# Earlier global maximum of the target scores: the last two tiles' scores projected straight on TensorE, with the hand-off around it reordered on all engines

A Trainium2 kernel in raw Bass, reviewed for correctness before it was run.

## The reference

~~~python
import numpy as np
import jax
import jax.numpy as jnp
def _softmax(x, axis=-1):
    return jax.nn.softmax(x, axis=axis)
def _gelu(x):
    return jax.nn.gelu(x, approximate=True)
def _silu(x):
    return jax.nn.silu(x)
def _sigmoid(x):
    return jax.nn.sigmoid(x)
def _layernorm(x, axis=-1, eps=1e-05):
    m = jnp.mean(x, axis=axis, keepdims=True)
    v = jnp.var(x, axis=axis, keepdims=True)
    return (x - m) / jnp.sqrt(v + eps)
def _scatter_add(tgt, idx, src, axis=0):
    return tgt.at[idx].add(src)
def _segment_sum(src, seg, n):
    return jax.ops.segment_sum(src, seg, n)
kernel_name = 'mk_adj_preln_d1_adj_r2_539ac5'
def setup_inputs(seed: int=0):
    np.random.seed(seed)
    _w = jnp.asarray
    def _rec_inputs():
        import jax
        import jax.numpy as jnp
        _gk = jax.random.key(seed)
        x = -0.0002928 + 1 * jax.random.normal(jax.random.fold_in(_gk, 1), (4096, 256), jnp.float32)
        _a = jax.random.bernoulli(jax.random.fold_in(_gk, 2), 0.00390625, (4096, 4096))
        adj = _a.astype(jnp.int32)
        return (x, adj)
    x, adj = _rec_inputs()
    def _L0_gnn_setup():
        import jax, jax.numpy as jnp
        import numpy as np
        N = 4096
        IN_F = 256
        OUT_F = 256
        ALPHA = 0.2
        NEG_INF = -9000000000000000.0
        key = jax.random.key(seed)
        k1, k2, k3, k4, k5 = jax.random.split(key, 5)
        x = jax.random.normal(k1, (N, IN_F), dtype=jnp.float32)
        adj = jax.random.randint(k2, (N, N), 0, 2, dtype=jnp.int32)
        W = jax.random.normal(k3, (OUT_F, IN_F), dtype=jnp.float32) / np.sqrt(IN_F)
        a1 = jax.random.normal(k4, (OUT_F,), dtype=jnp.float32) / np.sqrt(2 * OUT_F)
        a2 = jax.random.normal(k5, (OUT_F,), dtype=jnp.float32) / np.sqrt(2 * OUT_F)
        return {'x': x, 'adj': adj, 'W': W, 'a1': a1, 'a2': a2}
    _L0_gnn_all = _L0_gnn_setup()
    _L0_gnn_in = {k: v for k, v in _L0_gnn_all.items() if k in ('W', 'a1', 'a2')}
    del _L0_gnn_all
    return {'x': x, 'adj': adj, 'L0_gnn_W': _L0_gnn_in['W'], 'L0_gnn_a1': _L0_gnn_in['a1'], 'L0_gnn_a2': _L0_gnn_in['a2']}
def reference(x, adj, L0_gnn_W, L0_gnn_a1, L0_gnn_a2):
    import jax
    import jax.numpy as jnp
    def _L0_gnn_ref(x, adj, W, a1, a2):
        import jax, jax.numpy as jnp
        import numpy as np
        N = 4096
        IN_F = 256
        OUT_F = 256
        ALPHA = 0.2
        NEG_INF = -9000000000000000.0
        h = x @ W.T
        src = h @ a1
        dst = h @ a2
        e = jax.nn.leaky_relu(src[:, None] + dst[None, :], negative_slope=ALPHA)
        e = jnp.where(adj == 0, jnp.float32(NEG_INF), e)
        attention = jax.nn.softmax(e, axis=1)
        h_prime = attention @ h
        return h_prime
    h = jnp.maximum(_layernorm(x, axis=-1), 0.0)
    x = x + _L0_gnn_ref(h, adj, L0_gnn_W, L0_gnn_a1, L0_gnn_a2)
    return x
_drawn_inputs = setup_inputs
def setup_inputs(seed=0):
    import zlib
    import numpy as np
    out = dict(_drawn_inputs(seed))
    spreads = {}
    factors = {'L0_gnn_a1': 4.192}
    for name, (base, spread) in spreads.items():
        noise = np.random.default_rng([zlib.crc32(name.encode()), seed]).standard_normal(out[name].shape)
        drawn = base * np.exp(spread * noise) if base else spread * noise
        out[name] = jnp.asarray(drawn.astype(out[name].dtype))
    for name, factor in factors.items():
        out[name] = (out[name] * factor).astype(out[name].dtype)
    return out
~~~

## The kernel before

This version passed the check below.

Parts that the change does not touch are left out, as marked.

~~~python
import concourse.bass as bass
from concourse import mybir
from contextlib import ExitStack
import math
def gat_layer(nc, x, adj, adj_t, w, w_t, a1, a2, out):
    fp32, fp16, u32 = mybir.dt.float32, mybir.dt.float16, mybir.dt.uint32
    ALU, ACT, AX = mybir.AluOpType, mybir.ActivationFunctionType, mybir.AxisListType
    P = 128
    N, F = x.shape
    T = N // P
    KC = F // P
    FW = F + 2
    FD = F + 1
    EPS = 1e-5
    W_PARTS = (slice(0, F), slice(F, FW))
    RB = 8
    NG = T // RB
    WG = RB * P
    HALF = RB // 2
    U = 8
    Q = T // U
    R = 4
    AHEAD = 2
    BUSY_START, BUSY_SUMS, BUSY_SPLIT, BUSY_FIRST = 5, 1, 1, 1
    XB = 4
    CT = 512 // P
    CW = CT * P
    FIRST_PARTS = ((0, 2), (2, 4), (4, 8))
    X_CHUNKS = [(0, 2), (2, 4)] + [(a, a + XB) for a in range(XB, T, XB)]
    BATCHES = [(a, a + 2) for a in range(0, 2 * XB, 2)] + [(a, a + XB) for a in range(2 * XB, T, XB)]
    BATCH_OF = {t: m for m, (a, b) in enumerate(BATCHES) for t in range(a, b)}
    BY_VECTOR = [0, 2]
    BY_SCALAR = [1, 3] + list(range(4, T, 2))
    BY_GPSIMD = list(range(5, T, 2))
    EARLY_V = U
    RN = 8
    HN_UP = 2.0 ** 11
    W_UP = 2.0 ** 15
    P_UP = 2.0 ** 15
    H_DOWN = 2.0 ** -15
    ONE_UP = 2.0 ** 14
    DEN_LOW = 2.0 ** -6 * P_UP * ONE_UP
    DEN_TINY = 1e-30
    NEG_INF = -9e15
    SLOPE = 0.2
    GC = 4
    H_UP = HN_UP * W_UP * H_DOWN
    NORM_TINY = 1e-36
    ctx = ExitStack()
    with ctx:
        def sb(name, shape, dt=fp32):
            return ctx.enter_context(nc.sbuf_tensor(name, shape, dt))
        def sem(name):
            return ctx.enter_context(nc.semaphore(name))
        x_sb = sb("x_sb", [P, T, F])
        h_sb = sb("h_sb", [P, T, FW])
        v_sb = sb("v_sb", [P, T, 2, F + 2], fp16)
        c_row = sb("c_row", [P, N])
        adj_sb = sb("adj_sb", [P, R, WG], u32)
        p_sb = sb("p_sb", [P, R, WG])
        p_hi = sb("p_hi", [P, R, WG], fp16)
        p_lo = sb("p_lo", [P, R, WG], fp16)
        rows_sb = sb("rows_sb", [P, RB, FD])
        ident = sb("ident", [P, P])
        ones = sb("ones", [P, P])
        w_nat = sb("w_nat", [P, KC, F])
        w_f = sb("w_f", [P, KC, FW])
        w_hi = sb("w_hi", [P, KC, FW], fp16)
        w_lo = sb("w_lo", [P, KC, FW], fp16)
        a_rows = sb("a_rows", [2 * KC, P])
        a_sb = sb("a_sb", [P, 2, KC])
        squares = sb("squares", [P, KC, F])
        squares_a = sb("squares_a", [P, 2 * KC])
        sumsq = sb("sumsq", [P, 2])
        norms = sb("norms", [P, 2])
        w_scale = sb("w_scale", [P, 2])
        wa_scale = sb("wa_scale", [P, 1])
        wa_norm = sb("wa_norm", [P, 1])
        norm_tiny = sb("norm_tiny", [P, 1])
        w1_hi = sb("w1_hi", [P, KC, P], fp16)
        w1_lo = sb("w1_lo", [P, KC, P], fp16)
        exp_scale = sb("exp_scale", [P, 5])
        exp_bias = sb("exp_bias", [P, 1])
        den_scale = sb("den_scale", [P, 1])
        stats = sb("stats", [P, T, nc.vector.BN_STATS_DIM])
        moments = sb("moments", [P, T, 2])
        eps_sb = sb("eps_sb", [P, 1])
        std = sb("std", [P, T])
        rstd = sb("rstd", [P, T])
        shift = sb("shift", [P, T])
        hn_sb = sb("hn_sb", [P, RN, F])
        hnt_hi = sb("hnt_hi", [P, KC, R * P], fp16)
        hnt_lo = sb("hnt_lo", [P, KC, R * P], fp16)
        first_hi = sb("first_hi", [P, KC, WG], fp16)
        first_lo = sb("first_lo", [P, KC, WG], fp16)
        d_most = sb("d_most", [P, 1])
        d_lowest = sb("d_lowest", [P, 4])
        gp_args = sb("gp_args", [P, 2, T])
        gp = sb("gp", [P, 2, T])
        g_col = gp[:, 0, :]
        p_scale = gp[:, 1, :]
        c_blocks = sb("c_blocks", [P, T])
        table_ready = sb("table_ready", [P, 1])
        c_col = sb("c_col", [P, T])
        warm = sb("warm", [P, 1])
        den = sb("den", [P, T])
        inv_den = sb("inv_den", [P, T])
        c_turned = sb("c_turned", [T, P])
        den_least = sb("den_least", [P, 1])
        den_low = sb("den_low", [P, 1])
        den_is_low = sb("den_is_low", [P, 1])
        plain_needed = sb("plain_needed", [1, 1], mybir.dt.int32)
# ... lines 113 to 118 left out
        c_flat = nc.dram_tensor("c_flat", [T, P], fp32, kind="Internal").ap()
        ps = ctx.enter_context(nc.psum_tensor("ps", [P, 8, 512], fp32))
        bank_w, bank_n, bank_d, bank_s = 0, 1, 0, 2
        bank_h = 6
        banks_t = (4, 5, 1)
        TB = len(banks_t)
        a_turned = ps[:, bank_h + 1, 0:2 * KC]
        wa_in_psum = ps[:, bank_w, 0:2 * KC].rearrange("p (c n) -> p c n", c=KC)
        x_loaded = [sem(f"x_loaded{m}") for m in range(len(X_CHUNKS))]
        a_loaded = sem("a_loaded")
        a_all_turned = sem("a_all_turned")
# ... lines 130 to 132 left out
        pool_step = sem("pool_step")
        scales_ready = sem("scales_ready")
        w_nat_loaded = sem("w_nat_loaded")
        w_t_loaded = sem("w_t_loaded")
# ... lines 137 to 153 left out
        shift_ready = sem("shift_ready")
        hn_vector_ready = sem("hn_vector_ready")
        hn_scalar_ready = sem("hn_scalar_ready")
        hn_gpsimd_ready = sem("hn_gpsimd_ready")
        hn_turned = sem("hn_turned")
        hnt_hi_ready = sem("hnt_hi_ready")
        hnt_lo_ready = sem("hnt_lo_ready")
        h_done = sem("h_done")
        h_kept = sem("h_kept")
        d_part_ready = sem("d_part_ready")
        d_turned = sem("d_turned")
        c_bias_ready = sem("c_bias_ready")
        gp_args_ready = sem("gp_args_ready")
        d_step = sem("d_step")
        v_hi_early = sem("v_hi_early")
        last_but_one_kept = sem("last_but_one_kept")
        c_exp_ready = sem("c_exp_ready")
        c_col_ready = sem("c_col_ready")
        s_spread = sem("s_spread")
        gp_ready = sem("gp_ready")
        v_hi_ready = sem("v_hi_ready")
        v_lo_ready = sem("v_lo_ready")
        v_ones_ready = sem("v_ones_ready")
        weights_ready = sem("weights_ready")
        p_hi_ready = sem("p_hi_ready")
        p_lo_ready = sem("p_lo_ready")
        slot_free = sem("slot_free")
        rows_done = sem("rows_done")
        rows_kept = sem("rows_kept")
        den_ready = sem("den_ready")
        inv_den_ready = sem("inv_den_ready")
# ... lines 185 to 218 left out
        edges = adj_t.bitcast(u32)
        def turned(part, t):
            ring, first = (hnt_hi, first_hi) if part == "hi" else (hnt_lo, first_lo)
            return first[:, :, t * P:(t + 1) * P] if t < RB else ring[:, :, t % R * P:(t % R + 1) * P]
# ... lines 223 to 226 left out
        def _(sp):
# ... lines 228 to 245 left out
            for g in range(1, NG):
                load_c(g)
                if 1 + g < Q:
                    load_tiles(0, 1 + g, False)
            with sp.Fori(1, NG) as g:
                with sp.Fori(0, Q) as q:
                    load_tiles(g, q, False)
            for k in range(RB):
                sp.wait_ge(out_ready, (NG - 1) * RB + k + 1)
# ... lines 255 to 258 left out
            with sp.If(needed > 0):
# ... lines 260 to 264 left out
                with sp.Fori(0, T) as b:
# ... lines 266 to 269 left out
                    sp.sem_inc(blocks_finished, 1)
        @block.gpsimd
        def _(pool):
            nc.gpsimd.memset(ones[:], 1.0).then_inc(consts_ready, 1)
            nc.gpsimd.memset(eps_sb[:], EPS / HN_UP ** 2).then_inc(consts_ready, 1)
            pool.wait_ge(consts_ready, 2)
            nc.gpsimd.affine_select(out=ident[:], in_=ones[:], compare_op=ALU.is_equal, fill=0.0,
                                    base=0, pattern=[[-1, P]], channel_multiplier=1).then_inc(consts_ready, 1)
            nc.gpsimd.memset(norm_tiny[:], NORM_TINY).then_inc(norm_tiny_ready, 1)
            pool.sem_inc(rows_free, RB)
            nc.gpsimd.memset(v_sb[:, :, 0, F:FD], ONE_UP).then_inc(v_ones_ready, 1)
            for t in BY_GPSIMD:
                pool.wait_ge(shift_ready, BATCH_OF[t] + 1)
                if t >= RN:
                    pool.wait_ge(hn_turned, t - RN + 1)
                nc.gpsimd.tensor_scalar(hn_sb[:, t % RN, :], x_sb[:, t, :], moments[:, t, 0:1], rstd[:, t:t + 1],
                                        ALU.subtract, ALU.mult).then_inc(hn_gpsimd_ready, 1)
                if t == BY_GPSIMD[0]:
                    pool.wait_ge(w_hi_ready, 2)
                    nc.gpsimd.tensor_copy(w1_hi[:], w_hi[:, :, F:F + 1].to_broadcast([P, KC, P])).then_inc(w1_ready, 1)
                if t == BY_GPSIMD[1]:
                    pool.wait_ge(w_lo_ready, 2)
                    nc.gpsimd.tensor_copy(w1_lo[:], w_lo[:, :, F:F + 1].to_broadcast([P, KC, P])).then_inc(w1_ready, 1)
                if t == BY_GPSIMD[2]:
                    pool.wait_ge(norms_ready, 1)
                    nc.gpsimd.tensor_scalar(wa_norm[:], norms[:, 0:1], norms[:, 1:2], W_UP ** 2, ALU.mult, ALU.mult)\
                        .then_inc(pool_step, 1)
                    pool.wait_ge(pool_step, 1)
                    for n, factor in enumerate((-0.8, 0.8, 0.2, -0.2, -0.8 * H_DOWN)):
                        nc.gpsimd.tensor_scalar(exp_scale[:, n:n + 1], wa_norm[:], factor / H_UP, None, ALU.mult)\
                            .then_inc(scales_ready, 1)
                    pool.wait_ge(w_scale_ready, 1)
                    nc.gpsimd.tensor_scalar(den_scale[:], w_scale[:, 0:1], H_UP / ONE_UP / W_UP, None, ALU.mult)\
                        .then_inc(scales_ready, 1)
                    nc.gpsimd.tensor_scalar(den_low[:], w_scale[:, 0:1], DEN_LOW * H_UP / ONE_UP / W_UP, None, ALU.mult)\
                        .then_inc(scales_ready, 1)
            pool.wait_ge(c_blocks_ready, 1)
            for b in range(P // T):
                pool.dma_start(c_flat[:, b * T:(b + 1) * T], c_blocks[b * T:(b + 1) * T, :]).then_inc(c_flat_stored, 16)
# ... lines 309 to 317 left out
        def _(act):
# ... lines 319 to 323 left out
            def keep_h(t):
                act.wait_ge(h_done, t + 1)
                nc.scalar.activation(h_sb[:, t, :], ps[:, bank_h + t % 2, 0:FW], ACT.Copy, scale=H_DOWN)\
                    .then_inc(h_kept, 1)
            def normalise(t):
                act.wait_ge(shift_ready, BATCH_OF[t] + 1)
# ... lines 330 to 336 left out
            def split_hn_hi(t):
                act.wait_ge(hn_turned, t + 1)
                if t >= R:
                    act.wait_ge(h_done, t - R + 1)
                nc.scalar.activation(turned("hi", t), in_chunks(banks_t[t % TB]), ACT.Relu).then_inc(hnt_hi_ready, 1)
            act.wait_ge(consts_ready, 2)
# ... lines 343 to 354 left out
            act.wait_ge(w_scale_ready, 1)
            nc.scalar.activation(w_hi[:, :, 0:F], w_f[:, :, 0:F], ACT.Copy, scale=w_scale[:, 0:1]).then_inc(w_hi_ready, 1)
            std_of(1)
            act.wait_ge(wa_done, 1)
            act.wait_ge(wa_scale_ready, 1)
            nc.scalar.activation(w_hi[:, :, F:FW], wa_in_psum, ACT.Copy, scale=wa_scale[:, 0:1]).then_inc(w_hi_ready, 1)
            normalise(1)
            split_hn_hi(0)
# ... lines 363 to 432 left out
            split_hn_hi(26)
            normalise(28)
            keep_h(24)
            split_hn_hi(27)
            keep_h(25)
            normalise(30)
            split_hn_hi(28)
            keep_h(26)
            keep_h(27)
            split_hn_hi(29)
            split_hn_hi(30)
            keep_h(28)
            split_hn_hi(31)
            keep_h(29)
            nc.scalar.activation(table_ready[:], eps_sb[:], ACT.Exp)
            act.wait_ge(d_part_ready, 1)
            keep_h(T - 1)
            def values_hi(t):
                nc.scalar.activation(v_sb[:, bass.ds(t, 1), 0, 0:F], h_sb[:, bass.ds(t, 1), 0:F], ACT.Copy)\
                    .then_inc(v_hi_ready, 1)
            def exp_c(m):
                k0, k1 = FIRST_PARTS[m]
                bank, column = bank_s + k0 // CT, k0 % CT * P
                act.wait_ge(s_spread, k0 // CT + 1)
                nc.scalar.activation(c_row[:, k0 * P:k1 * P], ps[:, bank, column:column + (k1 - k0) * P], ACT.Exp,
                                     bias=exp_bias[:, 0:1], scale=exp_scale[:, 4:5]).then_inc(c_exp_ready, 1)
            def first_hi_part(m):
                k0, k1 = FIRST_PARTS[m]
                last = m == len(FIRST_PARTS) - 1
                if last:
                    act.wait_ge(weights_ready, 1)
                else:
                    act.wait_ge(part_weights_ready, m + 1)
                nc.scalar.activation(p_hi[:, 0, k0 * P:k1 * P], p_sb[:, 0, k0 * P:k1 * P], ACT.Copy, scale=p_scale[:, 0:1])\
                    .then_inc(p_hi_ready if last else part_hi_ready, 1)
            act.wait_ge(c_bias_ready, 1)
            exp_c(0)
            act.wait_ge(gp_args_ready, 1)
            nc.scalar.activation(gp[:], gp_args[:], ACT.Exp).then_inc(gp_ready, 1)
            exp_c(1)
            exp_c(2)
            act.wait_ge(gp_ready, 1)
            for m in range(len(FIRST_PARTS)):
                first_hi_part(m)
            act.wait_ge(h_kept, T - 1)
            act.wait_ge(last_but_one_kept, 1)
            nc.scalar.activation(c_col[:], h_sb[:, :, F], ACT.Exp, bias=exp_bias[:, 0:1], scale=exp_scale[:, 0:1])\
                .then_inc(c_col_ready, 1)
            def split_hi(u, t, n):
                act.wait_ge(weights_ready, n + (u + 1))
                act.wait_ge(slot_free, n + (u + 1))
                nc.scalar.activation(p_hi[:, u % R, :], p_sb[:, u % R, :], ACT.Copy, scale=p_scale[:, bass.ds(t, 1)])\
                    .then_inc(p_hi_ready, 1)
            def keep_rows(g):
                for k in range(RB):
                    act.wait_ge(rows_free, g * RB + (k + 1))
                    act.wait_ge(rows_done, g * RB + (k + 1))
                    nc.scalar.activation(rows_sb[:, k, :], ps[:, k, 0:FD], ACT.Copy).then_inc(rows_kept, 1)
                act.sem_inc(slot_free, 1)
            def tiles_group0(q, first, last):
                for u in range(U):
                    if u == U - 1 and not last or not first and u < U - 1:
                        values_hi(q * U + (u + 1))
                    if not (first and u == 0):
                        split_hi(u, q * U + u, q * U)
            tiles_group0(0, True, False)
            with act.Fori(1, Q - 1) as q:
                tiles_group0(q, False, False)
            tiles_group0(Q - 1, False, True)
            def tiles_later(g, ahead):
                for u in range(U):
# ... lines 504 to 514 left out
            with act.If(needed > 0):
                act.wait_ge(d_col_turned, 1)
                nc.scalar.activation(c_turned[:], ps[0:T, 0, 0:P], ACT.Copy).then_inc(d_row_kept, 1)
                with act.Fori(0, T) as b:
                    act.wait_ge(scores_ready, b + 1)
                    nc.scalar.activation(scores, scores, ACT.Exp, bias=row_max[:, 1:2], accum_out=row_sum[:])\
                        .then_inc(exp_ready, 1)
        @block.vector
        def _(dve):
            steps = [0]
            def link(instruction):
                steps[0] += 1
                instruction.then_inc(dve_step, 1)
# ... lines 528 to 543 left out
            def split_hn_lo(t):
                dve.wait_ge(hnt_hi_ready, t + 1)
                nc.vector.scalar_tensor_tensor(out=turned("lo", t), in0=in_chunks(banks_t[t % TB]), scalar=0.0,
                                               in1=turned("hi", t), op0=ALU.max, op1=ALU.subtract)\
                    .then_inc(hnt_lo_ready, 1)
            def normalise(t):
                if t >= RN:
# ... lines 551 to 553 left out
            def value_hi(t):
                dve.wait_ge(h_kept, t + 1)
                nc.vector.tensor_copy(v_sb[:, t, 0, 0:F], h_sb[:, t, 0:F]).then_inc(v_hi_early, 1)
            def value_lo(t):
                dve.wait_ge(v_hi_early, t + 1)
# ... lines 559 to 580 left out
            nc.vector.scalar_tensor_tensor(out=w_lo[:, :, 0:F], in0=w_f[:, :, 0:F], scalar=w_scale[:, 0:1],
                                           in1=w_hi[:, :, 0:F], op0=ALU.mult, op1=ALU.subtract).then_inc(w_lo_ready, 1)
            dve.wait_ge(wa_scale_ready, 1)
            dve.wait_ge(w_hi_ready, 2)
            nc.vector.scalar_tensor_tensor(out=w_lo[:, :, F:FW], in0=wa_in_psum, scalar=wa_scale[:, 0:1],
                                           in1=w_hi[:, :, F:FW], op0=ALU.mult, op1=ALU.subtract).then_inc(w_lo_ready, 1)
            normalise(2)
            split_hn_lo(0)
# ... lines 589 to 680 left out
            gather(31)
            value_lo(1)
            rstd_of(9)
            split_hn_lo(25)
            value_lo(2)
            value_lo(3)
            value_hi(6)
            split_hn_lo(26)
            split_hn_lo(27)
            value_lo(4)
            split_hn_lo(28)
            value_lo(5)
            split_hn_lo(29)
            value_hi(7)
            split_hn_lo(30)
            value_lo(6)
            value_lo(7)
            dve.wait_ge(h_kept, T - 3)
            link(nc.vector.tensor_reduce(d_most[:], h_sb[:, 0:T - 3, F + 1], AX.X, ALU.max))
            dve.wait_ge(scales_ready, 7)
            link(nc.vector.tensor_scalar(d_lowest[:, 0:1], d_most[:], exp_scale[:, 0:1], None, ALU.mult))
            split_hn_lo(31)
            dve.wait_ge(h_kept, T - 2)
            nc.vector.scalar_tensor_tensor(out=d_lowest[:, 1:2], in0=h_sb[:, T - 3, F + 1:FW], scalar=exp_scale[:, 0:1],
                                           in1=d_lowest[:, 0:1], op0=ALU.mult, op1=ALU.min).then_inc(d_step, 1)
            dve.wait_ge(h_done, T - 1)
            dve.wait_ge(d_step, 1)
            nc.vector.scalar_tensor_tensor(out=d_lowest[:, 2:3], in0=ps[:, bank_h + (T - 2) % 2, F + 1:FW],
                                           scalar=exp_scale[:, 4:5], in1=d_lowest[:, 1:2],
                                           op0=ALU.mult, op1=ALU.min).then_inc(d_step, 1)
            nc.vector.tensor_scalar(h_sb[:, T - 2, :], ps[:, bank_h + (T - 2) % 2, 0:FW], H_DOWN, None, ALU.mult)\
                .then_inc(last_but_one_kept, 1)
            dve.wait_ge(h_done, T)
            dve.wait_ge(d_step, 2)
            nc.vector.scalar_tensor_tensor(out=d_lowest[:, 3:4], in0=ps[:, bank_h + (T - 1) % 2, F + 1:FW],
                                           scalar=exp_scale[:, 4:5], in1=d_lowest[:, 2:3],
                                           op0=ALU.mult, op1=ALU.min).then_inc(d_part_ready, 1)
            dve.wait_ge(d_turned, 1)
            nc.vector.tensor_reduce(exp_bias[:], ps[:, bank_d, 0:P], AX.X, ALU.min).then_inc(c_bias_ready, 1)
            dve.wait_ge(c_bias_ready, 1)
            dve.wait_ge(h_kept, T - 1)
            dve.wait_ge(last_but_one_kept, 1)
            link(nc.vector.tensor_scalar(gp_args[:, 0, :], h_sb[:, :, F + 1], exp_scale[:, 1:2], exp_bias[:, 0:1],
                                         ALU.mult, ALU.add))
            nc.vector.tensor_scalar(gp_args[:, 1, :], gp_args[:, 0, :], 0.25, math.log(P_UP), ALU.mult, ALU.add)\
                .then_inc(gp_args_ready, 1)
            def values_lo(t, n):
                dve.wait_ge(v_hi_ready, n)
                nc.vector.tensor_tensor(v_sb[:, bass.ds(t, 1), 1, 0:F], h_sb[:, bass.ds(t, 1), 0:F],
                                        v_sb[:, bass.ds(t, 1), 0, 0:F], ALU.subtract).then_inc(v_lo_ready, 1)
            for m, (k0, k1) in enumerate(FIRST_PARTS):
                part = slice(k0 * P, k1 * P)
                dve.wait_ge(c_exp_ready, m + 1)
                if m == 0:
                    dve.wait_ge(gp_ready, 1)
                    dve.wait_ge(adj_loaded[0], 16)
                nc.vector.scalar_tensor_tensor(out=p_sb[:, 0, part], in0=c_row[:, part], scalar=g_col[:, 0:1],
                                               in1=adj_sb[:, 0, part], op0=ALU.max, op1=ALU.min)\
                    .then_inc(weights_ready if m == len(FIRST_PARTS) - 1 else part_weights_ready, 1)
            def edge_weights(u, t, loads, g):
                dve.wait_ge(adj_loaded[u % R], loads)
                nc.vector.scalar_tensor_tensor(out=p_sb[:, u % R, :], in0=c_row[:, bass.ds(g * WG, WG)],
                                               scalar=g_col[:, bass.ds(t, 1)], in1=adj_sb[:, u % R, :],
                                               op0=ALU.max, op1=ALU.min).then_inc(weights_ready, 1)
            def split_lo(u, t, n):
                dve.wait_ge(p_hi_ready, n + (u + 1))
                nc.vector.scalar_tensor_tensor(out=p_lo[:, u % R, :], in0=p_sb[:, u % R, :], scalar=p_scale[:, bass.ds(t, 1)],
                                               in1=p_hi[:, u % R, :], op0=ALU.mult, op1=ALU.subtract)\
                    .then_inc(p_lo_ready, 1)
            def inverses(g, half):
                a = half * HALF
                dve.wait_ge(rows_kept, g * RB + (a + HALF))
                nc.vector.tensor_scalar(den[:, bass.ds(g * RB + a, HALF)], rows_sb[:, a:a + HALF, F], den_scale[:, 0:1],
                                        DEN_TINY, ALU.mult, ALU.max).then_inc(den_ready, 1)
                dve.wait_ge(den_ready, g * 2 + (half + 1))
                nc.vector.reciprocal(inv_den[:, bass.ds(g * RB + a, HALF)], den[:, bass.ds(g * RB + a, HALF)])\
                    .then_inc(inv_den_ready, 1)
                dve.wait_ge(inv_den_ready, g * 2 + (half + 1))
            def rows_out(g, k):
                b = g * RB + k
                nc.vector.scalar_tensor_tensor(out=rows_sb[:, k:k + 1, 0:F], in0=rows_sb[:, k:k + 1, 0:F],
                                               scalar=inv_den[:, bass.ds(b, 1)], in1=x_sb[:, bass.ds(b, 1), :],
                                               op0=ALU.mult, op1=ALU.add).then_inc(out_ready, 1)
            def tiles_group0(q, first):
                for u in range(U):
# ... lines 766 to 770 left out
                    if first and u == 3:
                        dve.wait_ge(c_col_ready, 1)
                        nc.vector.transpose(c_blocks[:], c_col[:]).then_inc(c_blocks_ready, 1)
            def tiles(g, q, first):
                for u in range(U):
                    edge_weights(u, q * U + u, g * (32 * Q) + q * 32 + 16 * (u // R + 1), g)
# ... lines 777 to 784 left out
            with dve.Fori(1, Q) as q:
                tiles_group0(q, False)
            split_lo(U - 1, T - 1, T - U)
            dve.wait_ge(c_row_loaded, 16 * (NG - 1))
# ... lines 789 to 793 left out
            for k in range(0, RB, 2):
# ... lines 795 to 801 left out
                for n in (0, 1):
                    nc.vector.scalar_tensor_tensor(out=rows_sb[:, k + n, 0:F], in0=ps[:, k + n, 0:F],
                                                   scalar=inv_den[:, b + n:b + n + 1], in1=x_sb[:, b + n, :],
                                                   op0=ALU.mult, op1=ALU.add).then_inc(out_ready, 1)
            link(nc.vector.tensor_reduce(den_least[:], den[:], AX.X, ALU.min))
            nc.vector.tensor_tensor(den_is_low[:], den_least[:], den_low[:], ALU.is_lt).then_inc(low_ready, 1)
            dve.wait_ge(low_counted, 1)
            nc.vector.tensor_scalar(plain_needed[:], ps[0:1, 0, 0:1], 1.0, None, ALU.min).then_inc(plain_known, 1)
            dve.wait_ge(plain_known, 1)
            needed = dve.value_load(plain_needed[0:1, 0:1], min_val=0, max_val=1)
            with dve.If(needed > 0):
                link(nc.vector.tensor_scalar(unit[:], wa_norm[:], 1.0 / H_UP, None, ALU.mult))
                nc.vector.tensor_scalar(d_col[:], h_sb[:, :, F + 1], unit[:, 0:1], None, ALU.mult).then_inc(d_col_ready, 1)
                link(nc.vector.tensor_scalar(s_col[:], h_sb[:, :, F], unit[:, 0:1], None, ALU.mult))
                dve.wait_ge(stores_complete, 1)
                dve.wait_ge(d_row_loaded, 16)
                SCORE_STEPS = 8
# ... lines 819 to 848 left out
        def _(pe):
# ... lines 850 to 856 left out
            pe.wait_ge(a_loaded, 32)
            nc.tensor.transpose(a_turned, a_rows[:], ident[0:2 * KC, 0:2 * KC]).then_inc(a_all_turned, 1)
            keep_busy(bank_h, BUSY_SUMS)
            pe.wait_ge(w_nat_loaded, 16)
            pe.wait_ge(a_kept, 1)
            for c in range(KC):
                for o in range(KC):
                    last = nc.tensor.matmul(ps[:, bank_w, 2 * c:2 * c + 2], w_nat[:, o, c * P:(c + 1) * P], a_sb[:, :, o],
                                            start=(o == 0), stop=(o == KC - 1))
                if c == 0:
                    pe.wait_ge(sumsq_ready, 2)
                    nc.tensor.matmul(ps[:, bank_n, 0:2], ones[:], sumsq[:], start=True, stop=True).then_inc(sumsq_summed, 1)
            last.then_inc(wa_done, 1)
            keep_busy(bank_h, BUSY_SPLIT)
            def turn(t):
                for tiles_of, ready in ((BY_VECTOR, hn_vector_ready), (BY_SCALAR, hn_scalar_ready),
                                        (BY_GPSIMD, hn_gpsimd_ready)):
                    if t in tiles_of:
                        pe.wait_ge(ready, tiles_of.index(t) + 1)
                if t >= TB:
                    pe.wait_ge(hnt_lo_ready, t - TB + 1)
                for c in range(KC):
                    last = nc.tensor.transpose(ps[:, banks_t[t % TB], c * P:(c + 1) * P],
                                               hn_sb[:, t % RN, c * P:(c + 1) * P], ident[:])
                last.then_inc(hn_turned, 1)
            def project(t):
                pe.wait_ge(hnt_hi_ready, t + 1)
                if t >= 2:
                    pe.wait_ge(h_kept, t - 1)
                o = ps[:, bank_h + t % 2, 0:FW]
                if t == 0:
                    pe.wait_ge(w_hi_ready, 2)
                for c in range(KC):
                    nc.tensor.matmul(o, turned("hi", t)[:, c, :], w_hi[:, c, :], start=(c == 0), stop=False)
                if t == 0:
                    pe.wait_ge(w_lo_ready, 2)
                for c in range(KC):
                    nc.tensor.matmul(o, turned("hi", t)[:, c, :], w_lo[:, c, :], start=False, stop=False)
                pe.wait_ge(hnt_lo_ready, t + 1)
                for c in range(KC):
                    last = nc.tensor.matmul(o, turned("lo", t)[:, c, :], w_hi[:, c, :],
                                            start=False, stop=(c == KC - 1))
                last.then_inc(h_done, 1)
            def spread_s(m, c):
                part = slice(m * CW, (m + 1) * CW)
                last_chunk = c == KC - 1
                nc.tensor.matmul(ps[:, bank_s + m, :], w1_hi[:, c, :], first_hi[:, c, part], start=(c == 0), stop=False)
                nc.tensor.matmul(ps[:, bank_s + m, :], w1_lo[:, c, :], first_hi[:, c, part], start=False, stop=False)
                last = nc.tensor.matmul(ps[:, bank_s + m, :], w1_hi[:, c, :], first_lo[:, c, part],
                                        start=False, stop=last_chunk)
                if last_chunk:
                    last.then_inc(s_spread, 1)
            turn(0)
            keep_busy(bank_h, BUSY_FIRST)
            turn(1)
            for t in range(T):
                if RB <= t < T - 2:
                    turn(t + 2)
                project(t)
                if t < RB:
                    turn(t + 2)
                if t == RB - 1:
                    pe.wait_ge(w1_ready, 2)
                    spread_s(0, 0)
                    spread_s(0, 1)
            spread_s(1, 0)
            pe.wait_ge(d_part_ready, 1)
            nc.tensor.transpose(ps[:, bank_d, 0:P], d_lowest[:, 3:4].to_broadcast([P, P]), ident[:]).then_inc(d_turned, 1)
            spread_s(1, 1)
            def product(u, t, k, part, v, start, stop):
                width = F if v else FD
                return nc.tensor.matmul(ps[:, k, 0:width], part[:, u % R, k * P:(k + 1) * P],
                                        v_sb[:, bass.ds(t, 1), v, 0:width],
                                        start=start, stop=stop, skip_group_check=True)
            def sums(u, t, n, g, first):
                if not (first and g is None):
                    pe.wait_ge(p_hi_ready, n + (u + 1))
                for k in range(RB):
                    if first and g is None:
                        for m, (k0, _) in enumerate(FIRST_PARTS[:-1]):
                            if k == k0:
                                pe.wait_ge(part_hi_ready, m + 1)
                        if k == FIRST_PARTS[-1][0]:
                            pe.wait_ge(p_hi_ready, 1)
                    if first and g is not None:
                        pe.wait_ge(rows_kept, (g - 1) * RB + (k + 1))
                    product(u, t, k, p_hi, 0, first, False)
                    product(u, t, k, p_hi, 1, False, False)
                pe.wait_ge(p_lo_ready, n + (u + 1))
                for k in range(RB):
                    done = product(u, t, k, p_lo, 0, False, False)
                done.then_inc(slot_free, 1)
            def last_sums(t, n, closing):
                pe.wait_ge(p_lo_ready, n + U)
                for k in range(RB):
                    for u in range(U - closing, U):
                        product(u, t + u, k, p_hi, 0, False, False)
                        product(u, t + u, k, p_hi, 1, False, False)
                        done = product(u, t + u, k, p_lo, 0, False, u == U - 1)
                        if u < U - 1 and k == RB - 1:
                            done.then_inc(slot_free, 1)
                    done.then_inc(rows_done, 1)
            def tiles(g, q, first, last):
                n = q * U if g is None else g * T + q * U
                closing = 1 if g is None else 2
                for u in range(U - closing if last else U):
                    if g is None:
                        pe.wait_ge(v_lo_ready, n + (u + 1))
                    sums(u, q * U + u, n, g, first and u == 0)
                if last:
                    if g is None:
                        pe.wait_ge(v_lo_ready, T)
                    last_sums(q * U, n, closing)
            def group(g):
                tiles(g, 0, True, False)
                with pe.Fori(1, Q - 1) as q:
                    tiles(g, q, False, False)
# ... lines 974 to 978 left out
            pe.wait_ge(low_ready, 1)
            nc.tensor.matmul(ps[0:1, 0, 0:1], den_is_low[:], ones[:, 0:1], start=True, stop=True).then_inc(low_counted, 1)
            pe.wait_ge(plain_known, 1)
            needed = pe.value_load(plain_needed[0:1, 0:1], min_val=0, max_val=1)
            with pe.If(needed > 0):
                pe.wait_ge(d_col_ready, 1)
                nc.tensor.transpose(ps[0:T, 0, 0:P], d_col[:], ident[:]).then_inc(d_col_turned, 1)
                with pe.Fori(0, T) as b:
                    def turn_weights(n):
# ... lines 988 to 1003 left out
def kernel(x, adj, L0_gnn_W, L0_gnn_a1, L0_gnn_a2):
# ... lines 1005 to 1018 left out
    args = [nc.dram_tensor(name, a.shape, mybir.dt.from_np(a.dtype), kind="ExternalInput").ap()
            for name, a in arrays.items()]
    out = nc.dram_tensor("out", arrays["x"].shape, mybir.dt.float32, kind="ExternalOutput").ap()
# ... lines 1022 to 1024 left out
~~~

## The change

The softmax shift needs the largest target score over all 32 tiles, and the earlier version could form it only after the last tile had been projected. This version takes tiles 0 to 29 from the kept rows and from PSUM, and computes the scores of tiles 30 and 31 with a broadcast weight column (`w2_hi`, `w2_lo`) as soon as their transposed inputs exist. `spread_d` leaves both sets in one PSUM bank for a single max reduction. The exponentials and first edge weights can then start while the last two projections run, and the last two tiles' factors follow in a second small pass.

~~~diff
--- before.py
+++ after.py
@@ -20,12 +20,15 @@
     U = 8
     Q = T // U
     R = 4
     AHEAD = 2
+    LATE = 2
+    SOON = T - LATE
     BUSY_START, BUSY_SUMS, BUSY_SPLIT, BUSY_FIRST = 5, 1, 1, 1
     XB = 4
     CT = 512 // P
     CW = CT * P
+    SPREAD_AFTER = {RB - 1: (0, 0), RB: (0, 1), RB + 2: (1, 0), RB + 4: (1, 1)}
     FIRST_PARTS = ((0, 2), (2, 4), (4, 8))
     X_CHUNKS = [(0, 2), (2, 4)] + [(a, a + XB) for a in range(XB, T, XB)]
     BATCHES = [(a, a + 2) for a in range(0, 2 * XB, 2)] + [(a, a + XB) for a in range(2 * XB, T, XB)]
     BATCH_OF = {t: m for m, (a, b) in enumerate(BATCHES) for t in range(a, b)}
@@ -78,8 +81,10 @@
         wa_norm = sb("wa_norm", [P, 1])
         norm_tiny = sb("norm_tiny", [P, 1])
         w1_hi = sb("w1_hi", [P, KC, P], fp16)
         w1_lo = sb("w1_lo", [P, KC, P], fp16)
+        w2_hi = sb("w2_hi", [P, KC, P], fp16)
+        w2_lo = sb("w2_lo", [P, KC, P], fp16)
         exp_scale = sb("exp_scale", [P, 5])
         exp_bias = sb("exp_bias", [P, 1])
         den_scale = sb("den_scale", [P, 1])
         stats = sb("stats", [P, T, nc.vector.BN_STATS_DIM])
@@ -93,9 +98,10 @@
         hnt_lo = sb("hnt_lo", [P, KC, R * P], fp16)
         first_hi = sb("first_hi", [P, KC, WG], fp16)
         first_lo = sb("first_lo", [P, KC, WG], fp16)
         d_most = sb("d_most", [P, 1])
-        d_lowest = sb("d_lowest", [P, 4])
+        d_up = sb("d_up", [P, 2])
+        d_top = sb("d_top", [P, 1])
         gp_args = sb("gp_args", [P, 2, T])
         gp = sb("gp", [P, 2, T])
         g_col = gp[:, 0, :]
         p_scale = gp[:, 1, :]
@@ -165,9 +171,9 @@
         c_bias_ready = sem("c_bias_ready")
         gp_args_ready = sem("gp_args_ready")
         d_step = sem("d_step")
         v_hi_early = sem("v_hi_early")
-        last_but_one_kept = sem("last_but_one_kept")
+        w2_ready = sem("w2_ready")
         c_exp_ready = sem("c_exp_ready")
         c_col_ready = sem("c_col_ready")
         s_spread = sem("s_spread")
         gp_ready = sem("gp_ready")
@@ -289,8 +295,12 @@
                     nc.gpsimd.tensor_copy(w1_hi[:], w_hi[:, :, F:F + 1].to_broadcast([P, KC, P])).then_inc(w1_ready, 1)
                 if t == BY_GPSIMD[1]:
                     pool.wait_ge(w_lo_ready, 2)
                     nc.gpsimd.tensor_copy(w1_lo[:], w_lo[:, :, F:F + 1].to_broadcast([P, KC, P])).then_inc(w1_ready, 1)
+                if t == BY_GPSIMD[3]:
+                    nc.gpsimd.tensor_copy(w2_hi[:], w_hi[:, :, F + 1:FW].to_broadcast([P, KC, P])).then_inc(w2_ready, 1)
+                if t == BY_GPSIMD[4]:
+                    nc.gpsimd.tensor_copy(w2_lo[:], w_lo[:, :, F + 1:FW].to_broadcast([P, KC, P])).then_inc(w2_ready, 1)
                 if t == BY_GPSIMD[2]:
                     pool.wait_ge(norms_ready, 1)
                     nc.gpsimd.tensor_scalar(wa_norm[:], norms[:, 0:1], norms[:, 1:2], W_UP ** 2, ALU.mult, ALU.mult)\
                         .then_inc(pool_step, 1)
@@ -444,10 +454,8 @@
             keep_h(28)
             split_hn_hi(31)
             keep_h(29)
             nc.scalar.activation(table_ready[:], eps_sb[:], ACT.Exp)
-            act.wait_ge(d_part_ready, 1)
-            keep_h(T - 1)
             def values_hi(t):
                 nc.scalar.activation(v_sb[:, bass.ds(t, 1), 0, 0:F], h_sb[:, bass.ds(t, 1), 0:F], ACT.Copy)\
                     .then_inc(v_hi_ready, 1)
             def exp_c(m):
@@ -464,21 +472,27 @@
                 else:
                     act.wait_ge(part_weights_ready, m + 1)
                 nc.scalar.activation(p_hi[:, 0, k0 * P:k1 * P], p_sb[:, 0, k0 * P:k1 * P], ACT.Copy, scale=p_scale[:, 0:1])\
                     .then_inc(p_hi_ready if last else part_hi_ready, 1)
+            def exp_gp(tiles, n):
+                act.wait_ge(gp_args_ready, n)
+                nc.scalar.activation(gp[:, :, tiles], gp_args[:, :, tiles], ACT.Exp).then_inc(gp_ready, 1)
             act.wait_ge(c_bias_ready, 1)
             exp_c(0)
-            act.wait_ge(gp_args_ready, 1)
-            nc.scalar.activation(gp[:], gp_args[:], ACT.Exp).then_inc(gp_ready, 1)
+            exp_gp(slice(0, SOON), 1)
             exp_c(1)
+            keep_h(T - 2)
+            act.wait_ge(gp_ready, 1)
+            first_hi_part(0)
             exp_c(2)
-            act.wait_ge(gp_ready, 1)
-            for m in range(len(FIRST_PARTS)):
-                first_hi_part(m)
-            act.wait_ge(h_kept, T - 1)
-            act.wait_ge(last_but_one_kept, 1)
+            first_hi_part(1)
+            keep_h(T - 1)
+            first_hi_part(2)
+            exp_gp(slice(SOON, T), 2)
+            act.wait_ge(h_kept, T)
             nc.scalar.activation(c_col[:], h_sb[:, :, F], ACT.Exp, bias=exp_bias[:, 0:1], scale=exp_scale[:, 0:1])\
                 .then_inc(c_col_ready, 1)
+            act.wait_ge(gp_ready, 2)
             def split_hi(u, t, n):
                 act.wait_ge(weights_ready, n + (u + 1))
                 act.wait_ge(slot_free, n + (u + 1))
                 nc.scalar.activation(p_hi[:, u % R, :], p_sb[:, u % R, :], ACT.Copy, scale=p_scale[:, bass.ds(t, 1)])\
@@ -692,39 +706,29 @@
             value_lo(5)
             split_hn_lo(29)
             value_hi(7)
             split_hn_lo(30)
+            split_hn_lo(31)
+            dve.wait_ge(h_kept, SOON - 1)
+            link(nc.vector.tensor_reduce(d_most[:], h_sb[:, 0:SOON - 1, F + 1], AX.X, ALU.max))
+            link(nc.vector.tensor_scalar(d_up[:, 0:1], d_most[:], 1 / H_DOWN, None, ALU.mult))
+            dve.wait_ge(h_done, SOON)
+            nc.vector.tensor_scalar(d_up[:, 1:2], ps[:, bank_h + (SOON - 1) % 2, F + 1:FW], d_up[:, 0:1], None, ALU.max)\
+                .then_inc(d_part_ready, 1)
             value_lo(6)
+            dve.wait_ge(d_turned, 1)
+            dve.wait_ge(scales_ready, 7)
+            link(nc.vector.tensor_reduce(d_top[:], ps[:, bank_d, 0:(LATE + 1) * P], AX.X, ALU.max))
+            nc.vector.tensor_scalar(exp_bias[:], d_top[:], exp_scale[:, 4:5], None, ALU.mult).then_inc(c_bias_ready, 1)
+            def args(tiles):
+                link(nc.vector.tensor_scalar(gp_args[:, 0, tiles], h_sb[:, tiles, F + 1], exp_scale[:, 1:2],
+                                             exp_bias[:, 0:1], ALU.mult, ALU.add))
+                nc.vector.tensor_scalar(gp_args[:, 1, tiles], gp_args[:, 0, tiles], 0.25, math.log(P_UP), ALU.mult, ALU.add)\
+                    .then_inc(gp_args_ready, 1)
+            dve.wait_ge(c_bias_ready, 1)
+            dve.wait_ge(h_kept, SOON)
+            args(slice(0, SOON))
             value_lo(7)
-            dve.wait_ge(h_kept, T - 3)
-            link(nc.vector.tensor_reduce(d_most[:], h_sb[:, 0:T - 3, F + 1], AX.X, ALU.max))
-            dve.wait_ge(scales_ready, 7)
-            link(nc.vector.tensor_scalar(d_lowest[:, 0:1], d_most[:], exp_scale[:, 0:1], None, ALU.mult))
-            split_hn_lo(31)
-            dve.wait_ge(h_kept, T - 2)
-            nc.vector.scalar_tensor_tensor(out=d_lowest[:, 1:2], in0=h_sb[:, T - 3, F + 1:FW], scalar=exp_scale[:, 0:1],
-                                           in1=d_lowest[:, 0:1], op0=ALU.mult, op1=ALU.min).then_inc(d_step, 1)
-            dve.wait_ge(h_done, T - 1)
-            dve.wait_ge(d_step, 1)
-            nc.vector.scalar_tensor_tensor(out=d_lowest[:, 2:3], in0=ps[:, bank_h + (T - 2) % 2, F + 1:FW],
-                                           scalar=exp_scale[:, 4:5], in1=d_lowest[:, 1:2],
-                                           op0=ALU.mult, op1=ALU.min).then_inc(d_step, 1)
-            nc.vector.tensor_scalar(h_sb[:, T - 2, :], ps[:, bank_h + (T - 2) % 2, 0:FW], H_DOWN, None, ALU.mult)\
-                .then_inc(last_but_one_kept, 1)
-            dve.wait_ge(h_done, T)
-            dve.wait_ge(d_step, 2)
-            nc.vector.scalar_tensor_tensor(out=d_lowest[:, 3:4], in0=ps[:, bank_h + (T - 1) % 2, F + 1:FW],
-                                           scalar=exp_scale[:, 4:5], in1=d_lowest[:, 2:3],
-                                           op0=ALU.mult, op1=ALU.min).then_inc(d_part_ready, 1)
-            dve.wait_ge(d_turned, 1)
-            nc.vector.tensor_reduce(exp_bias[:], ps[:, bank_d, 0:P], AX.X, ALU.min).then_inc(c_bias_ready, 1)
-            dve.wait_ge(c_bias_ready, 1)
-            dve.wait_ge(h_kept, T - 1)
-            dve.wait_ge(last_but_one_kept, 1)
-            link(nc.vector.tensor_scalar(gp_args[:, 0, :], h_sb[:, :, F + 1], exp_scale[:, 1:2], exp_bias[:, 0:1],
-                                         ALU.mult, ALU.add))
-            nc.vector.tensor_scalar(gp_args[:, 1, :], gp_args[:, 0, :], 0.25, math.log(P_UP), ALU.mult, ALU.add)\
-                .then_inc(gp_args_ready, 1)
             def values_lo(t, n):
                 dve.wait_ge(v_hi_ready, n)
                 nc.vector.tensor_tensor(v_sb[:, bass.ds(t, 1), 1, 0:F], h_sb[:, bass.ds(t, 1), 0:F],
                                         v_sb[:, bass.ds(t, 1), 0, 0:F], ALU.subtract).then_inc(v_lo_ready, 1)
@@ -736,8 +740,11 @@
                     dve.wait_ge(adj_loaded[0], 16)
                 nc.vector.scalar_tensor_tensor(out=p_sb[:, 0, part], in0=c_row[:, part], scalar=g_col[:, 0:1],
                                                in1=adj_sb[:, 0, part], op0=ALU.max, op1=ALU.min)\
                     .then_inc(weights_ready if m == len(FIRST_PARTS) - 1 else part_weights_ready, 1)
+            dve.wait_ge(h_kept, T)
+            args(slice(SOON, T))
+            dve.wait_ge(gp_ready, 2)
             def edge_weights(u, t, loads, g):
                 dve.wait_ge(adj_loaded[u % R], loads)
                 nc.vector.scalar_tensor_tensor(out=p_sb[:, u % R, :], in0=c_row[:, bass.ds(g * WG, WG)],
                                                scalar=g_col[:, bass.ds(t, 1)], in1=adj_sb[:, u % R, :],
@@ -905,8 +912,20 @@
                 last = nc.tensor.matmul(ps[:, bank_s + m, :], w1_hi[:, c, :], first_lo[:, c, part],
                                         start=False, stop=last_chunk)
                 if last_chunk:
                     last.then_inc(s_spread, 1)
+            def spread_d():
+                pe.wait_ge(w2_ready, 2)
+                pe.wait_ge(hnt_lo_ready, T)
+                part = slice(SOON % R * P, (SOON % R + LATE) * P)
+                o = ps[:, bank_d, 0:LATE * P]
+                for c in range(KC):
+                    nc.tensor.matmul(o, w2_hi[:, c, :], hnt_hi[:, c, part], start=(c == 0), stop=False)
+                    nc.tensor.matmul(o, w2_lo[:, c, :], hnt_hi[:, c, part], start=False, stop=False)
+                    nc.tensor.matmul(o, w2_hi[:, c, :], hnt_lo[:, c, part], start=False, stop=(c == KC - 1))
+                pe.wait_ge(d_part_ready, 1)
+                nc.tensor.transpose(ps[:, bank_d, LATE * P:(LATE + 1) * P], d_up[:, 1:2].to_broadcast([P, P]), ident[:])\
+                  .then_inc(d_turned, 1)
             turn(0)
             keep_busy(bank_h, BUSY_FIRST)
             turn(1)
             for t in range(T):
@@ -916,14 +935,12 @@
                 if t < RB:
                     turn(t + 2)
                 if t == RB - 1:
                     pe.wait_ge(w1_ready, 2)
-                    spread_s(0, 0)
-                    spread_s(0, 1)
-            spread_s(1, 0)
-            pe.wait_ge(d_part_ready, 1)
-            nc.tensor.transpose(ps[:, bank_d, 0:P], d_lowest[:, 3:4].to_broadcast([P, P]), ident[:]).then_inc(d_turned, 1)
-            spread_s(1, 1)
+                if t in SPREAD_AFTER:
+                    spread_s(*SPREAD_AFTER[t])
+                if t == SOON - 1:
+                    spread_d()
             def product(u, t, k, part, v, start, stop):
                 width = F if v else FD
                 return nc.tensor.matmul(ps[:, k, 0:width], part[:, u % R, k * P:(k + 1) * P],
                                         v_sb[:, bass.ds(t, 1), v, 0:width],
~~~

## The check

The check is the build for the chip, then a run in the instruction-level simulator with its race detector on. The run must end, and the outputs must be finite and agree with the reference within bounds. The ways it can end:

A. it passes
B. a data race: two accesses to the same memory (SBUF, PSUM or DRAM) that nothing orders, a PSUM bank conflict among them
C. a semaphore race: a wait that different increments can meet, or an increment or clear that is not ordered with a wait and can change what the wait sees
D. deadlock or hang: instructions wait on each other for ever, whether the build finds the cycle, the simulator stops, or the run times out
E. NaN or inf turns up in an output or on the way
F. wrong values: finite, but they differ from the reference by more than the check allows
G. a read of memory that was never written or still holds another tile's data, or an access out of bounds
H. the build refuses the kernel: no space, an operand or instruction that the hardware rules do not allow, or a check of the builder such as low-precision accumulation
I. the chip stops the program with an error

## The review, before the run

**PSUM bank 7 around tile 29 (least trusted).** `project(29)` writes bank `bank_h + 29 % 2` = 7 and raises `h_done` to 30.
- ScalarE then runs `keep_h(29)`, gated only by `act.wait_ge(h_done, t + 1)`, and reads columns 0:258 of bank 7.
- VectorE runs `dve.wait_ge(h_done, SOON)`, also 30, and reads `ps[:, bank_h + (SOON - 1) % 2, F + 1:FW]`. That is the same bank on the same partitions.

An order between these two reads is missing. VectorE's last wait on ScalarE is `dve.wait_ge(h_kept, SOON - 1)` = 29, which is `keep_h(28)`. ScalarE waits for nothing from VectorE between `split_hn_hi(31)` and `keep_h(29)`. VectorE's wait for `h_kept` 30 comes only after the read.

The Trainium skill's PSUM page counts two engines in one bank and quadrant as a collision, read against read included. The old code avoided this. VectorE both read and kept tile 30. For tile 31 ScalarE held `act.wait_ge(d_part_ready, 1)` before `keep_h(T - 1)`, a wait no data hazard required. That wait is deleted, and tile 29 gets no counterpart.

The two can meet in time as well. After `hn_turned` 32, ScalarE does one split and VectorE does one split and two tiny ops while six matmuls finish.

**Bank 7 reuse.** `project(31)` waits for `h_kept` 30, which covers ScalarE. PE passes `pe.wait_ge(d_part_ready, 1)` in `spread_d` first, which covers VectorE. Safe.

**Bank 0.** `spread_d` writes columns 0:256 and the transpose writes 256:384, within 512. The transpose may clear written-bits, but the group is closed and the data stays. VectorE reduces after `d_turned`. The first product into bank 0 waits for `part_hi_ready`, which depends on that reduction. Safe.

**Banks 2 and 3.** `SPREAD_AFTER` starts at t = 7, when `project(7)` has waited for eight hi and eight lo tiles. Interleaved projections use banks 6 and 7 and turns use 4, 5 and 1, so the open groups survive. `exp_c(2)` now follows `first_hi_part(0)` but still precedes `first_hi_part(1)`, which releases k = 2 and 3. Safe.

**Banks 6 and 7 at the first products.** k ≥ 4 waits for `p_hi_ready`, raised by `first_hi_part(2)` after both last `keep_h` calls in ScalarE order. Safe.

**Ring slots.** `SOON % R` = 2, so the slice 256:512 holds tiles 30 and 31. `hnt_lo_ready` 32 implies `hnt_hi_ready` 32, and `turn(31)` is issued before `project(29)`. Safe.

**w2.** Pool copies at tiles 11 and 13, after its waits for `w_hi_ready` 2 and `w_lo_ready` 2. `w2_ready` reaches 2 against a wait of 2. Safe.

**Deadlock.** `part_weights_ready` 1 releases `first_hi_part(0)`, then `exp_c(2)`, then the third edge-weight part. VectorE's `h_kept` 32 is reached before ScalarE needs `gp_args_ready` 2. Of `h_kept`, `project(30)` and `project(31)` need only 29 and 30. No cycle.

**gp halves.** Columns 0:30 and 30:32 are disjoint. Both consumers wait for `gp_ready` 2 before later tiles. Counts for `gp_args_ready` and `h_kept` (now 32, ScalarE alone) match.

**Same-engine dependencies.** `d_most`, `d_up[:, 0:1]`, `d_top` and `gp_args` go through `link`. `exp_bias` is followed by a `c_bias_ready` wait.

**Numerics.** `1 / H_DOWN` returns kept scores to PSUM units exactly, and `exp_scale[:, 4:5]` carries H_DOWN. The max times a negative factor equals the old min. A different summation order can move the shift only by rounding.

**Space.** The w2 tiles add 1 KiB. Visible buffers come to about 207 KB of about 212,800 bytes. Six lines of allocations are hidden, so a small risk remains.

Chances: A 0.29, B 0.60, C 0.02, D 0.03, E 0.01, F 0.02, G 0.01, H 0.02, I 0.00.

Forecast: B.

## The result

The version failed with a data race.

~~~text
PsumBankConflict: PSUM bank conflict (core 0): DVE READ(ps) and the earlier Activation READ(ps) both use PSUM bank 7, partitions 0-31, and nothing orders them: the earlier instruction is Activation instruction #97 and engine DVE is only synchronized with Activation instructions through #96. Two engines may not access one 2048-byte PSUM bank within the same 32-partition quadrant at the same time, reads included and whether or not their bytes overlap (here partitions 0-127 on Activation and 0-127 on DVE): the bank is one single-ported RAM per partition and the hardware does not arbitrate. On trn2 the NEFF runs to completion and NRT reports TRAINIUM_NC_ERROR_TYPE_PSUM_COLLISION (NRT_EXEC_COMPLETED_WITH_ERR, code 1004), a colliding read can return corrupted data and a colliding Activation or DVE write is mostly dropped; measured for every pairing of a PE write, an Activation read or write and a DVE read or write in one block, clean across quadrants and across banks. Order the two with a semaphore wait, or put them on different banks. (neuron-cc's scheduler fences such pairs, in a pass concourse does not run; Tile serializes the accesses to each PSUM bank.)
Prior Instruction I-718 : ACT Activation wait:S[h_done]>=30 out=[dt.float32@h_sb_set+7482:[[8256, 128], [1, 258]]] in=[dt.float32@ps_set+3584:[[4096, 128], [1, 258]], 0, 0.000030517578125, 0] func=ActivationFunctionType.Copy  update:S[h_kept]++1
Current Instruction I-1608 : DVE TensorScalarPtr wait:S[h_done]>=30 out=[dt.float32@d_up_set+1:[[2, 128], [1, 1]]] in=[dt.float32@ps_set+3841:[[4096, 128], [1, 1]], dt.float32@d_up_set:[[2, 128], [1, 1]]] op0=AluOpType.max reverse0=False op1=AluOpType.bypass reverse1=False apply_transpose=False is_tensor_scalar_addr=False is_scalar_tensor_tensor=False is_tensor_tensor_scan=False negate_second_output=False  update:S[d_part_ready]++1
~~~

## The repair

A later version passed the same check. Against the failing version:

~~~diff
--- before.py
+++ after.py
@@ -93,19 +93,19 @@
         std = sb("std", [P, T])
         rstd = sb("rstd", [P, T])
         shift = sb("shift", [P, T])
         hn_sb = sb("hn_sb", [P, RN, F])
         hnt_hi = sb("hnt_hi", [P, KC, R * P], fp16)
         hnt_lo = sb("hnt_lo", [P, KC, R * P], fp16)
         first_hi = sb("first_hi", [P, KC, WG], fp16)
         first_lo = sb("first_lo", [P, KC, WG], fp16)
         d_most = sb("d_most", [P, 1])
-        d_up = sb("d_up", [P, 2])
+        d_up = sb("d_up", [P, 1])
         d_top = sb("d_top", [P, 1])
         gp_args = sb("gp_args", [P, 2, T])
         gp = sb("gp", [P, 2, T])
         g_col = gp[:, 0, :]
         p_scale = gp[:, 1, :]
         c_blocks = sb("c_blocks", [P, T])
         table_ready = sb("table_ready", [P, 1])
         c_col = sb("c_col", [P, T])
         warm = sb("warm", [P, 1])
@@ -704,21 +704,20 @@
             value_lo(4)
             split_hn_lo(28)
             value_lo(5)
             split_hn_lo(29)
             value_hi(7)
             split_hn_lo(30)
             split_hn_lo(31)
             dve.wait_ge(h_kept, SOON - 1)
             link(nc.vector.tensor_reduce(d_most[:], h_sb[:, 0:SOON - 1, F + 1], AX.X, ALU.max))
-            link(nc.vector.tensor_scalar(d_up[:, 0:1], d_most[:], 1 / H_DOWN, None, ALU.mult))
-            dve.wait_ge(h_done, SOON)
-            nc.vector.tensor_scalar(d_up[:, 1:2], ps[:, bank_h + (SOON - 1) % 2, F + 1:FW], d_up[:, 0:1], None, ALU.max)\
+            dve.wait_ge(h_kept, SOON)
+            nc.vector.tensor_scalar(d_up[:], h_sb[:, SOON - 1, F + 1:FW], d_most[:, 0:1], 1 / H_DOWN, ALU.max, ALU.mult)\
                 .then_inc(d_part_ready, 1)
             value_lo(6)
             dve.wait_ge(d_turned, 1)
             dve.wait_ge(scales_ready, 7)
             link(nc.vector.tensor_reduce(d_top[:], ps[:, bank_d, 0:(LATE + 1) * P], AX.X, ALU.max))
             nc.vector.tensor_scalar(exp_bias[:], d_top[:], exp_scale[:, 4:5], None, ALU.mult).then_inc(c_bias_ready, 1)
             def args(tiles):
                 link(nc.vector.tensor_scalar(gp_args[:, 0, tiles], h_sb[:, tiles, F + 1], exp_scale[:, 1:2],
                                              exp_bias[:, 0:1], ALU.mult, ALU.add))
@@ -917,19 +916,19 @@
                 pe.wait_ge(w2_ready, 2)
                 pe.wait_ge(hnt_lo_ready, T)
                 part = slice(SOON % R * P, (SOON % R + LATE) * P)
                 o = ps[:, bank_d, 0:LATE * P]
                 for c in range(KC):
                     nc.tensor.matmul(o, w2_hi[:, c, :], hnt_hi[:, c, part], start=(c == 0), stop=False)
                     nc.tensor.matmul(o, w2_lo[:, c, :], hnt_hi[:, c, part], start=False, stop=False)
                     nc.tensor.matmul(o, w2_hi[:, c, :], hnt_lo[:, c, part], start=False, stop=(c == KC - 1))
                 pe.wait_ge(d_part_ready, 1)
-                nc.tensor.transpose(ps[:, bank_d, LATE * P:(LATE + 1) * P], d_up[:, 1:2].to_broadcast([P, P]), ident[:])\
+                nc.tensor.transpose(ps[:, bank_d, LATE * P:(LATE + 1) * P], d_up[:, 0:1].to_broadcast([P, P]), ident[:])\
                   .then_inc(d_turned, 1)
             turn(0)
             keep_busy(bank_h, BUSY_FIRST)
             turn(1)
             for t in range(T):
                 if RB <= t < T - 2:
                     turn(t + 2)
                 project(t)
                 if t < RB:
~~~

## Which parts matter

Each of these was run through the same check:

- only the part of the repair at lines 102 to 102 (from `d_up = sb("d_up", [P, 2])`) of the failing version: was refused by the build ("IndexError: slice (Some(1), Some(2), None) for dimension 1 is out of range [0, 1] for [128, 1] /   line 1039, in kernel: gat_layer(nc, *args, out) /   line 536, in gat_layer: @block.vector")
- only the part of the repair at lines 713 to 715 (from `link(nc.vector.tensor_scalar(d_up[:, 0:1], d_most[:], 1 / H_DOWN, None`) of the failing version: was refused by the build ("AssertionError: tensor_scalar free size mismatch: AP[0] has 2 elements per partition, AP[1] has 1 elements per partition /   line 1038, in kernel: gat_layer(nc, *args, out) /   line 536, in gat_layer: @block.vector")
- only the part of the repair at lines 926 to 926 (from `nc.tensor.transpose(ps[:, bank_d, LATE * P:(LATE + 1) * P], d_up[:, 1:`) of the failing version: failed with a data race, as before
- the repair without its part at lines 102 to 102 (from `d_up = sb("d_up", [P, 2])`) of the failing version: was refused by the build ("AssertionError: tensor_scalar free size mismatch: AP[0] has 2 elements per partition, AP[1] has 1 elements per partition /   line 1038, in kernel: gat_layer(nc, *args, out) /   line 536, in gat_layer: @block.vector")
- the repair without its part at lines 713 to 715 (from `link(nc.vector.tensor_scalar(d_up[:, 0:1], d_most[:], 1 / H_DOWN, None`) of the failing version: was refused by the build ("IndexError: slice (Some(1), Some(2), None) for dimension 1 is out of range [0, 1] for [128, 1] /   line 1039, in kernel: gat_layer(nc, *args, out) /   line 536, in gat_layer: @block.vector")
- the repair without its part at lines 926 to 926 (from `nc.tensor.transpose(ps[:, bank_d, LATE * P:(LATE + 1) * P], d_up[:, 1:`) of the failing version: was refused by the build ("IndexError: slice (Some(1), Some(2), None) for dimension 1 is out of range [0, 1] for [128, 1] /   line 1038, in kernel: gat_layer(nc, *args, out) /   line 854, in gat_layer: @block.tensor")

## Why

**The fault.** Two engines read PSUM bank 7 after the same event, and nothing orders them.

`project(29)` writes `ps[:, bank_h + t % 2, 0:FW]`. With `bank_h` = 6 and 29 % 2 = 1, that is bank 7. Its last matmul raises `h_done` to 30.

On ScalarE, `keep_h(29)` waits `act.wait_ge(h_done, t + 1)`, which is 30, and copies columns 0 to 257. The tool shows this read as `ps_set+3584`, and 3584 = 7 × 512.

On VectorE, the new line `dve.wait_ge(h_done, SOON)` also waits for 30, since `SOON` = 32 − 2. The next instruction reads `ps[:, bank_h + (SOON - 1) % 2, F + 1:FW]`. That is bank 7, column 257, and 3841 = 3584 + 257.

Both instructions in the report carry `wait:S[h_done]>=30`. One increment releases both, so either may go first.

**What VectorE knew of ScalarE.** ScalarE's order is `keep_h(28)`, `split_hn_hi(31)`, `keep_h(29)`. `dve.wait_ge(h_kept, SOON - 1)` waits for 29, which covers `keep_h(28)`. `split_hn_lo(31)` waits for `hnt_hi_ready` 32, which covers `split_hn_hi(31)`. No wait before VectorE's read covers the next instruction. This fits the report: VectorE is synchronised through #96, and the clash is with #97.

In the other direction, nothing makes `keep_h(29)` wait for VectorE's read.

**How the change let it in.** The earlier version read tile 29's score from `h_sb` after `h_kept` 30. It took only the scores of tiles 30 and 31 straight from their projections in PSUM on VectorE. VectorE itself kept tile 30, and for tile 31 ScalarE held `act.wait_ge(d_part_ready, 1)` before `keep_h(T - 1)`. The change moved VectorE's PSUM read to tile 29, which ScalarE keeps, without a comparable wait. Deleting the old wait does no harm for tile 31, because VectorE no longer reads that tile's projection in bank 7; its scores now come from bank 0.

**The repair.** Lines 713 to 715 remove the fault. VectorE now waits `dve.wait_ge(h_kept, SOON)` and reads `h_sb[:, SOON - 1, F + 1:FW]`. VectorE's read of tile 29 in bank 7 no longer exists, and the SBUF read follows the copy that wrote it. This is a cure, not a silenced check.

The arithmetic is kept: `ALU.max, ALU.mult` takes the maximum of kept scores, then multiplies by `1 / H_DOWN` = 2^15. The separate scaling step disappears.

Line 102 narrows `d_up` to one column and line 926 transposes that column. They make the shapes agree and do not touch the race.

The part runs agree as far as they go. Line 926 alone fails with the race as before. Every other partial form is refused by the build over the width of `d_up` or a slice of it. No run therefore shows lines 713 to 715 curing the race without their companions.

A smaller repair, not run, replaces `dve.wait_ge(h_done, SOON)` with `dve.wait_ge(h_kept, SOON)` and leaves the PSUM read in place. It puts VectorE's read after ScalarE's.

**Not settled.** The report shows a missing order, not how far the two reads would overlap in time. What the repair's longer wait costs is not shown. The repaired version keeps the rest of the change and passed, so no other part of it fails this check.

## On a chip

Yes, if the two reads overlap in time: the Trainium skill's page "PSUM — Partial Sum Buffer" reports that a ScalarE read and a VectorE read of one bank and quadrant raise `PSUM_COLLISION`, with status 1004, and mostly return wrong data. Here that could damage the kept row block of tile 29 in `h_sb` or the maximum behind `exp_bias`. No chip run of this kernel is shown.

## The review in hindsight

The forecast and the cause were right. The deciding step was setting `keep_h(29)` beside `dve.wait_ge(h_done, SOON)`, seeing that both wait for 30 on bank 7, and then asking for an order between two reads that share no data hazard.

One step was imprecise: "VectorE's last wait on ScalarE is `dve.wait_ge(h_kept, SOON - 1)` = 29, which is `keep_h(28)`." That is the last wait in code order, but not the furthest ScalarE instruction VectorE is ordered after. `split_hn_lo(31)` had already waited for `hnt_hi_ready` 32, raised by `split_hn_hi(31)`, which stands after `keep_h(28)`. The gap was exactly one instruction, as the tool's #96 and #97 say. The conclusion is unaffected.

## What to carry to other kernels

When a change moves a PSUM read to another tile or engine, list every access to that bank and find a semaphore order between each pair on different engines, reads against reads included. Two engines released by the same increment of one semaphore are not ordered by it. A wait that no data hazard explains may be keeping two engines off one bank, so when the accesses around it move, check whether the new pair needs its own. Reading the SBUF copy after its completion semaphore, as the repair does, removes that pair of PSUM reads.
